# A change to a kernel

A Trainium2 kernel in Tile for eight cores. Each change is traced through the code before it is run; then its result is given, and at the end why.

## The inputs

From the reference program:

~~~python
kernel_name = 'mk_seq_preln_d1_jaxref_r4_62671c'
~~~

The reference program's inputs, by name, type and shape, before any split over the cores:

~~~text
L0_attn_x: bfloat16 [16, 512, 256]
L0_attn_A_log: bfloat16 [256, 16]
L0_attn_D_param: bfloat16 [256]
L0_attn_W_x: bfloat16 [96, 256]
L0_attn_W_dt: bfloat16 [256, 64]
L0_attn_b_dt: bfloat16 [256]
L0_ffn_sim_matrix: bfloat16 [256, 16]
L0_ffn_gates: bfloat16 [16]
L0_ffn_q_proj: bfloat16 [16, 256, 64]
L0_ffn_k_proj: bfloat16 [16, 256, 64]
L0_ffn_v_proj: bfloat16 [16, 256, 64]
L0_ffn_o_proj: bfloat16 [16, 64, 256]
~~~

## The kernel

This version passes the check below. Lines that stand in the diff are not repeated here, as marked.

~~~python
from concourse import mybir
import concourse.bass as bass
F = mybir.ActivationFunctionType
ALU = mybir.AluOpType
AX = mybir.AxisListType
BF = mybir.dt.bfloat16
F16 = mybir.dt.float16
F32 = mybir.dt.float32
U32 = mybir.dt.uint32
EPS = 1e-5
NS, L, D = 2, 512, 256
NT = NS * L // 128
NE, HD = 16, 64
NST = 16
def input_shard_spec():
    return {"L0_attn_x": (("core_a", "core_b", "hbm"), None, None)}
def kernel(tc, ins, outs):
    nc = tc.nc
    v, act, pe, gp = nc.vector, nc.scalar, nc.tensor, nc.gpsimd
    x_in = ins["L0_attn_x"]
    out = outs[0]
    from contextlib import ExitStack
    with ExitStack() as ctx:
        cst = ctx.enter_context(tc.sbuf_pool(name="cst", bufs=1))
        shr = ctx.enter_context(tc.sbuf_pool(name="shr", bufs=1))
        big2 = ctx.enter_context(tc.sbuf_pool(name="big2", bufs=2))
        wk = ctx.enter_context(tc.sbuf_pool(name="wk", bufs=2))
        sm = ctx.enter_context(tc.sbuf_pool(name="sm", bufs=4))
        ps_b = ctx.enter_context(tc.psum_pool(name="ps_b", bufs=2))
        ps_y = ctx.enter_context(tc.psum_pool(name="ps_y", bufs=2))
        ps_p = ctx.enter_context(tc.psum_pool(name="ps_p", bufs=2))
        ps_m = ctx.enter_context(tc.psum_pool(name="ps_m", bufs=2))
        dram = ctx.enter_context(tc.tile_pool(name="dr", bufs=1, space=bass.MemoryType.DRAM))
# ... lines 34 to 62 stand in the diff
                cs = slice(k * 128, (k + 1) * 128)
                nc.sync.dma_start(out=dst[:, :, 0, :], in_=ins["L0_ffn_q_proj"][:, cs, :].rearrange("e c d -> c e d"))
                nc.sync.dma_start(out=dst[:, :, 1, :], in_=ins["L0_ffn_k_proj"][:, cs, :].rearrange("e c d -> c e d"))
# ... lines 66 to 73 stand in the diff
        v.tensor_copy(identb[:], ident[:])
        cmask = cst.tile([128, 128], BF, name="cmask")
        gp.memset(cmask[:], 0.0)
# ... lines 77 to 97 stand in the diff
        xn = cst.tile([128, NT, D], H16, name="xn")
        xnT = cst.tile([128, 2, NS * L], H16, name="xnT")
        bcT = cst.tile([96, NS * L], H16, name="bcT")
        btd = cst.tile([128, NT, NST], F32, name="btd")
# ... lines 102 to 297 stand in the diff
            v.scalar_tensor_tensor(msk[:], lg[:], 0.0, msk[:], ALU.is_gt, ALU.max)
            ws = sm.tile([128, 1], F32, name="ws")
            rw = sm.tile([128, NE], F32, name="rw")
# ... lines 301 to 358 stand in the diff
                cc.wait_inc(recv, 16, acquire=[ev[:]])
# ... lines 360 to 393 stand in the diff
~~~

## The check

Each version is built for the chip and then run in the instruction-level simulator with its race detector on. The run must end, and the outputs must be finite and agree with the reference within bounds. A version can fail by a data race, a semaphore race, a deadlock, NaN or inf, wrong values, a read of memory that it has not written, or a refusal by the build. The simulator fills memory that was never written with NaN and refuses most reads of bytes that still belong to an earlier tile. Tile gives a tile its slot at its first write; tiles of one tag take their slots in the order in which the code first writes them, while other ready work may be reordered; a deadlock over slots is found when the kernel is built.

## Change 1, to the kernel above

~~~diff
--- before.py
+++ after.py
@@ -34,29 +34,31 @@
         def bank(pool, name, dt=F32):
             n = 512 if dt == F32 else 1024
             return pool.tile([128, n], dt, name=name)
+        ET = mybir.EngineType
+        ctx.enter_context(tc.manual_schedule(engines={ET.PE, ET.DVE, ET.Activation, ET.Pool}))
         H16 = F16
         xs = cst.tile([128, NT, D], BF, name="xs")
         xv = x_in.rearrange("s (j p) d -> p j s d", p=128)
         xsv = xs[:].rearrange("p (j s) d -> p j s d", s=2)
+        wx_s = cst.tile([96, D], BF, name="wx_s")
+        wdt_s = cst.tile([128, 2, 64], BF, name="wdt_s")
+        wdtT = cst.tile([65, D], BF, name="wdtT")
+        alog = cst.tile([128, 2, NST], BF, name="alog")
+        dpar = cst.tile([128, 2], BF, name="dpar")
+        sim = cst.tile([128, 2, NE], BF, name="sim")
+        gat = cst.tile([128, NE], BF, name="gat")
+        wall = cst.tile([128, 2, 3072], BF, name="wall")
+        wo = cst.tile([128, 8, D], BF, name="wo")
         nc.sync.dma_start(out=xsv[:, 0], in_=xv[:, 0])
-        wx_s = cst.tile([96, D], BF, name="wx_s")
-        nc.scalar.dma_start(out=wx_s[:], in_=ins["L0_attn_W_x"][:, :])
-        wdt_s = cst.tile([128, 2, 64], BF, name="wdt_s")
-        nc.scalar.dma_start(out=wdt_s[:], in_=ins["L0_attn_W_dt"].rearrange("(k p) r -> p k r", p=128))
+        nc.sync.dma_start(out=wx_s[:], in_=ins["L0_attn_W_x"][:, :])
+        nc.sync.dma_start(out=wdt_s[:], in_=ins["L0_attn_W_dt"].rearrange("(k p) r -> p k r", p=128))
+        nc.sync.dma_start(out=alog[:], in_=ins["L0_attn_A_log"].rearrange("(k p) n -> p k n", p=128))
+        nc.sync.dma_start(out=wdtT[64:65, :], in_=ins["L0_attn_b_dt"][:].unsqueeze(0))
         for j in range(1, 4):
             nc.sync.dma_start(out=xsv[:, j], in_=xv[:, j])
-        wdtT = cst.tile([65, D], BF, name="wdtT")
-        nc.scalar.dma_start(out=wdtT[64:65, :], in_=ins["L0_attn_b_dt"][:].unsqueeze(0))
-        alog = cst.tile([128, 2, NST], BF, name="alog")
-        nc.scalar.dma_start(out=alog[:], in_=ins["L0_attn_A_log"].rearrange("(k p) n -> p k n", p=128))
-        dpar = cst.tile([128, 2], BF, name="dpar")
-        nc.scalar.dma_start(out=dpar[:], in_=ins["L0_attn_D_param"].rearrange("(k p) -> p k", p=128))
-        sim = cst.tile([128, 2, NE], BF, name="sim")
-        nc.scalar.dma_start(out=sim[:], in_=ins["L0_ffn_sim_matrix"].rearrange("(k p) e -> p k e", p=128))
-        gat = cst.tile([128, NE], BF, name="gat")
-        nc.scalar.dma_start(out=gat[:], in_=ins["L0_ffn_gates"][:].partition_broadcast(128))
-        wall = cst.tile([128, 2, 3072], BF, name="wall")
-        wo = cst.tile([128, 8, D], BF, name="wo")
+        nc.sync.dma_start(out=dpar[:], in_=ins["L0_attn_D_param"].rearrange("(k p) -> p k", p=128))
+        nc.sync.dma_start(out=sim[:], in_=ins["L0_ffn_sim_matrix"].rearrange("(k p) e -> p k e", p=128))
+        nc.sync.dma_start(out=gat[:], in_=ins["L0_ffn_gates"][:].partition_broadcast(128))
         def load_big():
             for k in range(2):
                 dst = wall[:, k, 0:2048].rearrange("p (e s d) -> p e s d", e=NE, s=2)
@@ -66,8 +68,11 @@
                 dv = wall[:, k, 2048:3072].rearrange("p (e d) -> p e d", e=NE)
                 nc.sync.dma_start(out=dv, in_=ins["L0_ffn_v_proj"][:, cs, :].rearrange("e c d -> c e d"))
             nc.sync.dma_start(out=wo[:], in_=ins["L0_ffn_o_proj"].rearrange("(g two) d c -> (two d) g c", two=2))
+        act.preload_act_table_set("natural_log_exp_and_others")
         ones = cst.tile([128, 128], H16, name="ones")
         v.memset(ones[:], 1.0)
+        epst = cst.tile([128, 1], F32, name="epst")
+        v.memset(epst[:], EPS)
         identb = cst.tile([128, 128], BF, name="identb")
         ident = cst.tile([128, 128], H16, name="ident")
         gp.affine_select(out=ident[:], in_=ones[:], pattern=[[-1, 128]], compare_op=ALU.is_equal, fill=0.0, base=0, channel_multiplier=1)
@@ -77,21 +82,16 @@
         gp.affine_select(out=cmask[:], in_=cmask[:], pattern=[[-1, 128]], compare_op=ALU.is_ge, fill=-1e30, base=0, channel_multiplier=1)
         iota = cst.tile([128, NE], F32, name="iota")
         gp.iota(iota[:], pattern=[[1, NE]], base=0, channel_multiplier=0, allow_small_or_imprecise_dtypes=True)
-        nhalf = cst.tile([128, 16], F32, name="nhalf")
-        v.memset(nhalf[:], -0.5)
-        phalf = cst.tile([128, 16], F32, name="phalf")
-        v.memset(phalf[:], 0.5)
         dlT = cst.tile([65, NS * L], H16, name="dlT")
         gp.memset(dlT[64:65, :], 1.0)
+        a0 = shr.tile([128, 2, 2, NST, 128], H16, name="a0", tag="shr")
+        a1 = cst.tile([128, 2, 6, NST, 128], H16, name="a1")
+        a_t = {}
+        for i in range(NT):
+            a_t[i] = (a0, i) if i < 2 else (a1, i - 2)
+        for k in range(2):
+            gp.memset(a0[:, k, :, :, 0:1], 0.0)
         wxT = cst.tile([128, 2, 96], BF, name="wxT")
-        pt = bank(ps_m, "misc", BF)
-        for k in range(2):
-            pe.transpose(pt[:, k * 128:k * 128 + 96], wx_s[:, k * 128:(k + 1) * 128], identb[0:96, 0:96])
-        act.copy(wxT[:], pt[:, 0:256].rearrange("p (k c) -> p k c", k=2)[:, :, 0:96])
-        pt = bank(ps_m, "misc", BF)
-        for k in range(2):
-            pe.transpose(pt[0:64, k * 128:(k + 1) * 128], wdt_s[:, k, :], identb[:])
-        act.copy(wdtT[0:64, :], pt[0:64, 0:256])
         st = cst.tile([128, NT, 6], F32, name="st")
         mv = cst.tile([128, NT, 2], F32, name="mv")
         rs = cst.tile([128, NT], F32, name="rs")
@@ -102,196 +102,215 @@
         dtT = cst.tile([128, 2, NS * L], F32, name="dtT")
         u = cst.tile([128, NT, D], H16, name="u")
         cdr = dram.tile([NST, NS * L], H16, name="cdr")
-        cbs = {}
-        def load_c(j):
-            cb = big2.tile([128, NST, 256], H16, name="cb")
-            d = nc.sync.dma_start(out=cb[:], in_=cdr[:, j * 256:j * 256 + 256].partition_broadcast(128))
-            cbs[j] = cb
-            return d
-        def prologue(i0, i1):
-            n = i1 - i0
-            for i in range(i0, i1):
-                v.bn_stats(st[:, i, :], xs[:, i, :])
-                v.bn_aggr(mv[:, i, :], st[:, i, :])
-            v.tensor_scalar(rs[:, i0:i1], mv[:, i0:i1, 1], EPS, None, ALU.add)
-            gp.tensor_tensor(rs[:, i0:i1], rs[:, i0:i1], nhalf[:, 0:n], ALU.pow)
-            for i in range(i0, i1):
-                v.tensor_scalar(xn[:, i, :], xs[:, i, :], mv[:, i, 0:1], rs[:, i:i + 1], ALU.subtract, ALU.mult)
-            for q in range(i0, i1, 2):
-                pt = bank(ps_m, "misc", H16)
-                for i in (q, q + 1):
-                    for k in range(2):
-                        pe.transpose(pt[:, k * 256 + (i - q) * 128:k * 256 + (i - q) * 128 + 128], xn[:, i, k * 128:(k + 1) * 128], ident[:])
-                act.copy(xnT[:, :, q * 128:(q + 2) * 128], pt[:, 0:512].rearrange("p (k t) -> p k t", k=2))
-            pp = bank(ps_p, "pp")
-            tl = slice(i0 * 128, i1 * 128)
-            nt = n * 128
-            for k in range(2):
-                pe.matmul(pp[0:96, 0:nt], wxT[:, k, :], xnT[:, k, tl], start=k == 0, stop=k == 1)
-            act.copy(dlT[0:64, tl], pp[0:64, 0:nt])
-            act.copy(bcT[64:96, tl], pp[64:96, 0:nt])
-            nc.sync.dma_start(out=cdr[:, tl], in_=bcT[80:96, tl])
-            pbt = bank(ps_m, "misc")
-            for i in range(i0, i1):
-                for k in range(2):
-                    pe.matmul(pbt[:, (i - i0) * 16:(i - i0) * 16 + 16], xnT[:, k, i * 128:(i + 1) * 128], wxT[:, k, 64:80], start=k == 0, stop=k == 1)
-            act.copy(btd[:, i0:i1, :], pbt[:, 0:n * 16].rearrange("p (j n) -> p j n", n=16))
-            if n == 2:
-                pd = bank(ps_p, "pp")
-                for k in range(2):
-                    pe.matmul(pd[:, k * 256:k * 256 + 256], wdtT[:, k * 128:(k + 1) * 128], dlT[:, tl], start=True, stop=True)
-                act.activation(dtT[:, :, tl], pd[:].rearrange("p (k t) -> p k t", k=2), F.Softplus)
-            else:
-                for k in range(2):
-                    pd = bank(ps_p, "pp")
-                    pe.matmul(pd[:, 0:nt], wdtT[:, k * 128:(k + 1) * 128], dlT[:, tl], start=True, stop=True)
-                    act.activation(dtT[:, k, tl], pd[:, 0:nt], F.Softplus)
-            for q in range(i0, i1, 2):
-                pd = bank(ps_p, "pp")
-                for i in (q, q + 1):
-                    pe.matmul(pd[:, (i - q) * 256:(i - q + 1) * 256], dlT[:, i * 128:(i + 1) * 128], wdtT[:, :], start=True, stop=True)
-                dtt = wk.tile([128, 2, D], F32, name="dtt", bufs=1)
-                act.activation(dtt[:], pd[:].rearrange("p (q d) -> p q d", q=2), F.Softplus)
-                v.tensor_tensor(u[:, q:q + 2, :], dtt[:], xn[:, q:q + 2, :], ALU.mult)
-        a_t = {}
-        def exps(i0, i1, k, n0, n1):
-            for n in range(n0, n1):
-                dst, off = a_t[i0]
-                if i0 == 0:
-                    act.activation(dst[:, k, :, n, 1:128], dtT[:, k, 0:256].rearrange("p (i t) -> p i t", i=2)[:, :, 1:128], F.Exp, scale=aneg[:, k, n:n + 1])
-                else:
-                    act.activation(dst[:, k, :, n, 1:128], dtT[:, k, i0 * 128:i1 * 128].rearrange("p (i t) -> p i t", i=i1 - i0)[:, :, 1:128], F.Exp, scale=aneg[:, k, n:n + 1])
-        prologue(0, 2)
         aneg = cst.tile([128, 2, NST], F32, name="aneg")
-        act.activation(aneg[:], alog[:], F.Exp)
-        v.tensor_scalar(aneg[:], aneg[:], -1.0, None, ALU.mult)
-        a0 = shr.tile([128, 2, 2, NST, 128], H16, name="a0", tag="shr")
-        a1 = cst.tile([128, 2, 6, NST, 128], H16, name="a1")
-        for i in range(2):
-            a_t[i] = (a0, i)
-        for i in range(2, NT):
-            a_t[i] = (a1, i - 2)
-        for k in range(2):
-            gp.memset(a0[:, k, :, :, 0:1], 0.0)
-            gp.memset(a1[:, k, :, :, 0:1], 0.0)
         afirst = cst.tile([128, 2, 6, NST], F32, name="afirst")
-        d = load_c(0)
-        with tc.issue_after(d.ins):
-            load_big()
-        exps(0, 2, 0, 0, 16)
         diagD = cst.tile([128, 2, 128], H16, name="diagD")
-        for k in range(2):
-            v.tensor_scalar(diagD[:, k, :], ident[:], dpar[:, k:k + 1], None, ALU.mult)
         ost = cst.tile([128, NT, D], BF, name="ost")
         qT = cst.tile([64, NS * L], BF, name="qT")
         kT = cst.tile([64, NS * L], BF, name="kT")
         vv = cst.tile([128, NT, HD], BF, name="vv")
         kTv = kT[:].rearrange("p (j s t) -> p j s t", s=2, t=128)
-        fixs, dgbs, yps = {}, {}, {}
         simN = cst.tile([128, 2, NE], H16, name="simN")
         sg = cst.tile([128, NE], F32, name="sg")
-        def ffn_consts():
-            act.activation(sg[:], gat[:], F.Tanh, scale=0.5)
-            v.tensor_scalar(sg[:], sg[:], 0.5, 0.5, ALU.mult, ALU.add)
-            sq32 = cst.tile([128, 2, NE], F32, name="sq32")
-            v.tensor_tensor(sq32[:], sim[:], sim[:], ALU.mult)
-            ones32 = cst.tile([128, 128], F32, name="ones32")
-            gp.memset(ones32[:], 1.0)
-            pn = bank(ps_m, "misc")
-            for k in range(2):
-                pe.matmul(pn[:, 0:NE], ones32[:], sq32[:, k, :], start=k == 0, stop=k == 1)
-            rinve = cst.tile([128, NE], F32, name="rinve")
-            v.tensor_copy(rinve[:], pn[:, 0:NE])
-            gp.tensor_tensor(rinve[:], rinve[:], phalf[:], ALU.pow)
-            v.tensor_scalar(rinve[:], rinve[:], 1e-12, None, ALU.max)
-            v.reciprocal(rinve[:], rinve[:])
-            for k in range(2):
-                v.tensor_tensor(simN[:, k, :], sim[:, k, :], rinve[:], ALU.mult)
-        def diag(dst, col):
-            gp.affine_select(out=dst, in_=col.unsqueeze(2).to_broadcast([128, NST, 128]), pattern=[[0, NST], [-1, 128]], compare_op=ALU.is_equal, fill=0.0, base=0, channel_multiplier=1)
-        def scan_k(tiles, k):
-            for i in tiles:
-                if k == 0:
-                    dgb = wk.tile([128, NST, 128], H16, name="dgb")
-                    diag(dgb[:], btd[:, i, :])
-                    dgbs[i] = dgb
-            hs = {i: wk.tile([128, NST, 128], H16, name="h", bufs=5) for i in tiles}
+        cbs, dgbs, yps, fixs, hs = {}, {}, {}, {}, {}
+        def load_c(j):
+            cb = big2.tile([128, NST, 256], H16, name="cb")
+            cbs[j] = cb
+            return nc.sync.dma_start(out=cb[:], in_=cdr[:, j * 256:j * 256 + 256].partition_broadcast(128))
+        def rsqrt(dst, src, bias):
+            act.activation(dst, src, F.Ln, bias=bias)
+            act.activation(dst, dst, F.Exp, scale=-0.5)
+        def ln_stats(i0, i1):
+            for i in range(i0, i1):
+                v.bn_stats(st[:, i, :], xs[:, i, :])
+            for i in range(i0, i1):
+                v.bn_aggr(mv[:, i, :], st[:, i, :])
+            rsqrt(rs[:, i0:i1], mv[:, i0:i1, 1], epst[:])
+        def ln_apply(i0, i1):
+            for i in range(i0, i1):
+                v.tensor_scalar(xn[:, i, :], xs[:, i, :], mv[:, i, 0:1], rs[:, i:i + 1], ALU.subtract, ALU.mult)
+        def ln_tr(q):
+            pt = bank(ps_m, "misc", H16)
+            for i in (q, q + 1):
+                for k in range(2):
+                    pe.transpose(pt[:, k * 256 + (i - q) * 128:k * 256 + (i - q) * 128 + 128], xn[:, i, k * 128:(k + 1) * 128], ident[:])
+            act.copy(xnT[:, :, q * 128:(q + 2) * 128], pt[:, 0:512].rearrange("p (k t) -> p k t", k=2))
+        def proj_x(i0, i1, eng):
+            n = i1 - i0
+            tl = slice(i0 * 128, i1 * 128)
+            pp = bank(ps_p, "pp")
+            for k in range(2):
+                pe.matmul(pp[0:96, 0:n * 128], wxT[:, k, :], xnT[:, k, tl], start=k == 0, stop=k == 1)
+            pbt = bank(ps_m, "misc")
+            for i in range(i0, i1):
+                for k in range(2):
+                    pe.matmul(pbt[:, (i - i0) * 16:(i - i0) * 16 + 16], xnT[:, k, i * 128:(i + 1) * 128], wxT[:, k, 64:80], start=k == 0, stop=k == 1)
+            act.copy(dlT[0:64, tl], pp[0:64, 0:n * 128])
+            eng(bcT[64:96, tl], pp[64:96, 0:n * 128])
+            nc.sync.dma_start(out=cdr[:, tl], in_=bcT[80:96, tl])
+            eng(btd[:, i0:i1, :], pbt[:, 0:n * 16].rearrange("p (j n) -> p j n", n=16))
+        def sp_T(q):
+            tl = slice(q * 128, q * 128 + 256)
+            pd = bank(ps_p, "pp")
+            for k in range(2):
+                pe.matmul(pd[:, k * 256:k * 256 + 256], wdtT[:, k * 128:(k + 1) * 128], dlT[:, tl], start=True, stop=True)
+            act.activation(dtT[:, :, tl], pd[:].rearrange("p (k t) -> p k t", k=2), F.Softplus)
+        dtts = {}
+        def sp_u(q):
+            pd = bank(ps_p, "pp")
+            for i in (q, q + 1):
+                pe.matmul(pd[:, (i - q) * 256:(i - q + 1) * 256], dlT[:, i * 128:(i + 1) * 128], wdtT[:, :], start=True, stop=True)
+            dtt = wk.tile([128, 2, D], F32, name="dtt", bufs=2)
+            act.activation(dtt[:], pd[:].rearrange("p (q d) -> p q d", q=2), F.Softplus)
+            dtts[q] = dtt
+        def mk_u(q):
+            v.tensor_tensor(u[:, q:q + 2, :], dtts[q][:], xn[:, q:q + 2, :], ALU.mult)
+        def exp_n(i0, i1, k, n):
+            dst, off = a_t[i0]
+            act.activation(dst[:, k, off:off + i1 - i0, n, 1:128], dtT[:, k, i0 * 128:i1 * 128].rearrange("p (i t) -> p i t", i=i1 - i0)[:, :, 1:128], F.Exp, scale=aneg[:, k, n:n + 1])
+        def diag(dst, col, e=gp, m=NST):
+            if e is gp:
+                gp.affine_select(out=dst, in_=col.unsqueeze(2).to_broadcast([128, m, 128]), pattern=[[0, m], [-1, 128]], compare_op=ALU.is_equal, fill=0.0, base=0, channel_multiplier=1)
+            else:
+                e.tensor_tensor(dst, identb[:].unsqueeze(1).to_broadcast([128, m, 128]), col.unsqueeze(2).to_broadcast([128, m, 128]), ALU.mult)
+        def mk_dgb(i):
+            dgb = wk.tile([128, NST, 128], H16, name="dgb")
+            diag(dgb[:], btd[:, i, :])
+            dgbs[i] = dgb
+        ln_stats(0, 2)
+        act.activation(aneg[:], alog[:], F.Exp)
+        ln_apply(0, 2)
+        v.tensor_scalar(aneg[:], aneg[:], -1.0, None, ALU.mult)
+        pt = bank(ps_m, "misc", BF)
+        for k in range(2):
+            pe.transpose(pt[:, k * 128:k * 128 + 96], wx_s[:, k * 128:(k + 1) * 128], identb[0:96, 0:96])
+        v.tensor_copy(wxT[:], pt[:, 0:256].rearrange("p (k c) -> p k c", k=2)[:, :, 0:96])
+        ln_tr(0)
+        pt = bank(ps_m, "misc", BF)
+        for k in range(2):
+            pe.transpose(pt[0:64, k * 128:(k + 1) * 128], wdt_s[:, k, :], identb[:])
+        v.tensor_copy(wdtT[0:64, :], pt[0:64, 0:256])
+        proj_x(0, 2, v.tensor_copy)
+        act.preload_act_table_set("softplus")
+        sp_T(0)
+        sp_u(0)
+        act.preload_act_table_set("natural_log_exp_and_others")
+        mk_dgb(0)
+        mk_dgb(1)
+        for k in range(2):
+            gp.memset(a1[:, k, :, :, 0:1], 0.0)
+        d = load_c(0)
+        with tc.issue_after(d.ins):
+            load_big()
+        mk_u(0)
+        for k in range(2):
+            v.tensor_scalar(diagD[:, k, :], ident[:], dpar[:, k:k + 1], None, ALU.mult)
+        for n in range(NST):
+            exp_n(0, 2, 0, n)
+        order = []
+        for k in range(2):
             for g in range(4):
-                for i in tiles:
-                    ad, off = a_t[i]
-                    av = ad[:, k, off]
-                    fix = fixs.get((i, k))
-                    h = hs[i]
-                    pb = bank(ps_b, "pb")
-                    pe.matmul(pb[:], u[:, i, k * 128:(k + 1) * 128], dgbs[i][:, 4 * g:4 * g + 4, :], start=True, stop=fix is None)
-                    if fix is not None:
-                        pe.matmul(pb[:].rearrange("p (n t) -> p n t", n=4)[:, :, 0], ident[:], fix[:, 4 * g:4 * g + 4], start=False, stop=True)
-                    v.tensor_tensor_scan(h[:, 4 * g:4 * g + 4, :].rearrange("p n t -> p (n t)"), av[:, 4 * g:4 * g + 4, :].rearrange("p n t -> p (n t)"), pb[:], 0.0, ALU.mult, ALU.add)
-            for i in tiles:
-                h = hs[i]
-                if i + 2 < NT:
-                    fix = sm.tile([128, NST], H16, name="fix", bufs=6)
-                    v.tensor_tensor(fix[:].unsqueeze(2), afirst[:, k, i, :].unsqueeze(2), h[:, :, 127:128], ALU.mult)
-                    fixs[(i + 2, k)] = fix
-                if k == 0:
-                    yp = bank(ps_y, "yp")
-                    yps[i] = yp
-                    pe.matmul(yp[:, 0:D], identb[:], xs[:, i, :], start=True, stop=False)
-                    for kk in range(2):
-                        pe.matmul(yp[:, kk * 128:(kk + 1) * 128], xnT[:, kk, i * 128:(i + 1) * 128], diagD[:, kk, :], start=False, stop=False)
-                yp = yps[i]
-                hc = h
-                ct = cbs[i // 2][:, :, (i % 2) * 128:(i % 2) * 128 + 128]
-                for (e, n0, n1) in ((gp, 0, 8), (gp, 8, 16)):
-                    e.tensor_tensor(hc[:, n0:n1, :], h[:, n0:n1, :], ct[:, n0:n1, :], ALU.mult)
-                for n in range(NST):
-                    pe.matmul(yp[:, k * 128:(k + 1) * 128], hc[:, n, :], ident[:], start=False, stop=(k == 1 and n == NST - 1))
-        F_ = {}
-        def ffn_a(i):
+                order += [(0, k, g), (1, k, g)]
+        for i in range(2, NT):
+            for k in range(2):
+                for g in range(4):
+                    order.append((i, k, g))
+        pbs = {}
+        def emit_pb(sl):
+            i, k, g = order[sl]
+            fix = fixs.get((i, k))
+            pb = bank(ps_b, "pb")
+            pe.matmul(pb[:], u[:, i, k * 128:(k + 1) * 128], dgbs[i][:, 4 * g:4 * g + 4, :], start=True, stop=fix is None)
+            if fix is not None:
+                pe.matmul(pb[:].rearrange("p (n t) -> p n t", n=4)[:, :, 0], ident[:], fix[:, 4 * g:4 * g + 4], start=False, stop=True)
+            pbs[sl] = pb
+        def emit_scan(sl):
+            i, k, g = order[sl]
+            if g == 0:
+                hs[(i, k)] = wk.tile([128, NST, 128], H16, name="h", bufs=5)
+            h = hs[(i, k)]
+            ad, off = a_t[i]
+            v.tensor_tensor_scan(h[:, 4 * g:4 * g + 4, :].rearrange("p n t -> p (n t)"), ad[:, k, off, 4 * g:4 * g + 4, :].rearrange("p n t -> p (n t)"), pbs[sl][:], 0.0, ALU.mult, ALU.add)
+            if g == 3 and i + 2 < NT:
+                fix = sm.tile([128, NST], H16, name="fix", bufs=6)
+                v.tensor_tensor(fix[:].unsqueeze(2), afirst[:, k, i, :].unsqueeze(2), h[:, :, 127:128], ALU.mult)
+                fixs[(i + 2, k)] = fix
+        def cmul(i, k, n0, n1, e):
+            h = hs[(i, k)]
+            ct = cbs[i // 2][:, :, (i % 2) * 128:(i % 2) * 128 + 128]
+            e.tensor_tensor(h[:, n0:n1, :], h[:, n0:n1, :], ct[:, n0:n1, :], ALU.mult)
+        def ymm(i, k, n0, n1):
+            h = hs[(i, k)]
+            if k == 0 and n0 == 0:
+                yp = bank(ps_y, "yp")
+                yps[i] = yp
+                pe.matmul(yp[:, 0:D], identb[:], xs[:, i, :], start=True, stop=False)
+                for kk in range(2):
+                    pe.matmul(yp[:, kk * 128:(kk + 1) * 128], xnT[:, kk, i * 128:(i + 1) * 128], diagD[:, kk, :], start=False, stop=False)
+            yp = yps[i]
+            for n in range(n0, n1):
+                pe.matmul(yp[:, k * 128:(k + 1) * 128], h[:, n, :], ident[:], start=False, stop=(k == 1 and n == NST - 1))
+        def ffn(i):
+            j, s = i // 2, i % 2
+            last = i == NT - 1
             yp = yps[i]
             st2 = sm.tile([128, 6], F32, name="st2")
             mv2 = sm.tile([128, 2], F32, name="mv2")
             v.bn_stats(st2[:], yp[:, 0:D])
             v.bn_aggr(mv2[:], st2[:])
+            yield
             r2 = sm.tile([128, 1], F32, name="r2")
-            v.tensor_scalar(r2[:], mv2[:, 1:2], EPS, None, ALU.add)
-            gp.tensor_tensor(r2[:], r2[:], nhalf[:, 0:1], ALU.pow)
-            x1 = wk.tile([128, D], BF, name="x1")
+            rsqrt(r2[:], mv2[:, 1:2], epst[:])
+            x1 = wk.tile([128, D], BF, name="x1", bufs=3)
             act.copy(x1[:], yp[:, 0:D])
+            yield
             xn2 = wk.tile([128, D], H16, name="xn2")
             v.tensor_scalar(xn2[:], yp[:, 0:D], mv2[:, 0:1], r2[:], ALU.subtract, ALU.mult)
             rn = sm.tile([128, 1], F32, name="rn")
             v.scalar_tensor_tensor(rn[:], mv2[:, 1:2], r2[:], r2[:], ALU.mult, ALU.mult)
             v.tensor_scalar(rn[:], rn[:], float(D), 1e-24, ALU.mult, ALU.max)
-            gp.tensor_tensor(rn[:], rn[:], nhalf[:, 0:1], ALU.pow)
+            yield
             pt = bank(ps_m, "misc", H16)
             for k in range(2):
                 pe.transpose(pt[:, k * 128:(k + 1) * 128], xn2[:, k * 128:(k + 1) * 128], ident[:])
+            yield
             x2T = wk.tile([128, 2, 128], H16, name="x2T")
             act.copy(x2T[:], pt[:, 0:256].rearrange("p (k t) -> p k t", k=2))
+            rsqrt(rn[:], rn[:], 0.0)
+            yield
+            qa = wk.tile([128, 3072], BF, name="qa")
+            pps = {}
+            def proj(c):
+                pps[c] = bank(ps_p, "pp")
+                for k in range(2):
+                    pe.matmul(pps[c][:], x2T[:, k, :], wall[:, k, c * 512:(c + 1) * 512], start=k == 0, stop=k == 1)
+            def evac(c, e=act.copy):
+                e(qa[:, c * 512:(c + 1) * 512], pps[c][:])
             pl = bank(ps_m, "misc")
             for k in range(2):
                 pe.matmul(pl[:, 0:NE], x2T[:, k, :], simN[:, k, :], start=k == 0, stop=k == 1)
+            proj(0)
+            yield
             lg = sm.tile([128, NE], F32, name="lg")
             v.scalar_tensor_tensor(lg[:], pl[:, 0:NE], rn[:], sg[:], ALU.mult, ALU.subtract)
-            qa = wk.tile([128, 3072], BF, name="qa")
-            for c in range(6):
-                pp = bank(ps_p, "pp")
-                for k in range(2):
-                    pe.matmul(pp[:], x2T[:, k, :], wall[:, k, c * 512:(c + 1) * 512], start=k == 0, stop=k == 1)
-                act.copy(qa[:, c * 512:(c + 1) * 512], pp[:])
             m8 = sm.tile([128, 8], F32, name="m8")
             i8 = sm.tile([128, 8], U32, name="i8")
             v.max(m8[:], lg[:])
-            v.max_index(i8[:], m8[:], lg[:])
-            ina = sm.tile([128, 1], U32, name="ina")
-            v.tensor_scalar(ina[:], m8[:, 0:1], 0.0, None, ALU.is_le)
+            evac(0)
+            proj(1)
             nm = sm.tile([128, 1], F32, name="nm")
             v.tensor_scalar(nm[:], m8[:, 0:1], -1.0, 0.0, ALU.mult, ALU.min)
             gl = sm.tile([128, NE], F32, name="gl")
             v.tensor_scalar(gl[:], lg[:], 0.0, None, ALU.max)
+            yield
+            v.max_index(i8[:], m8[:], lg[:])
+            ina = sm.tile([128, 1], U32, name="ina")
+            v.tensor_scalar(ina[:], m8[:, 0:1], 0.0, None, ALU.is_le)
             ew = sm.tile([128, NE], F32, name="ew")
             act.activation(ew[:], gl[:], F.Exp, bias=nm[:])
+            evac(1)
+            proj(2)
+            yield
             msk = sm.tile([128, NE], F32, name="msk")
             v.tensor_scalar(msk[:], iota[:], i8[:, 1:2], ina[:], ALU.is_equal, ALU.mult)
             v.scalar_tensor_tensor(msk[:], iota[:], i8[:, 0:1], msk[:], ALU.is_equal, ALU.max)
@@ -301,58 +320,84 @@
             v.scalar_tensor_tensor(rw[:], ew[:], 1.0, msk[:], ALU.mult, ALU.mult, accum_out=ws[:])
             v.reciprocal(ws[:], ws[:])
             v.tensor_scalar(rw[:], rw[:], ws[:], None, ALU.mult)
+            evac(2)
+            proj(3)
             dgw = wk.tile([128, NE, 128], BF, name="dgw")
-            diag(dgw[:], rw[:])
-            F_[i] = (x1, qa, dgw)
-        def ffn_b(i):
-            j, s = i // 2, i % 2
-            x1, qa, dgw = F_[i]
+            if last:
+                diag(dgw[:, 0:8, :], rw[:, 0:8], m=8)
+                diag(dgw[:, 8:16, :], rw[:, 8:16], e=v, m=8)
+            else:
+                diag(dgw[:], rw[:])
+            yield
+            evac(3, v.tensor_copy if last else act.copy)
+            proj(4)
+            yield
+            evac(4)
+            proj(5)
+            yield
+            evac(5, v.tensor_copy if last else act.copy)
+            yield
             pq = bank(ps_m, "misc")
             for e in range(NE):
                 pe.matmul(pq[:, 0:128], qa[:, e * 128:(e + 1) * 128], dgw[:, e, :], start=e == 0, stop=e == NE - 1)
+            yield
             ti = slice(i * 128, (i + 1) * 128)
             act.mul(qT[:, ti], pq[0:64, 0:128], 0.125)
             act.copy(kT[:, ti], pq[64:128, 0:128])
             pv = bank(ps_m, "misc")
             for e in range(NE):
                 pe.matmul(pv[:, 0:HD], dgw[:, e, :], qa[:, 2048 + e * HD:2048 + (e + 1) * HD], start=e == 0, stop=e == NE - 1)
-            act.copy(vv[:, i, :], pv[:, 0:HD])
+            yield
             nk = (j + 1) * 128
             sc = bank(ps_m, "misc")
             pe.matmul(sc[:, 0:nk], qT[:, ti], kTv[:, 0:j + 1, s, :], start=True, stop=False)
             pe.matmul(sc[:, nk - 128:nk], identb[:], cmask[:], start=False, stop=True)
+            act.copy(vv[:, i, :], pv[:, 0:HD])
+            yield
             mx = sm.tile([128, 1], F32, name="mx")
             v.tensor_reduce(mx[:], sc[:, 0:nk], AX.X, ALU.max, negate=True)
             pr = wk.tile([128, L], BF, name="pr")
             rsum = sm.tile([128, 1], F32, name="rsum")
             act.activation(pr[:, 0:nk], sc[:, 0:nk], F.Exp, bias=mx[:], accum_out=rsum[:])
+            yield
             v.reciprocal(rsum[:], rsum[:])
             pt = bank(ps_m, "misc", BF)
             for b in range(j + 1):
                 pe.transpose(pt[:, b * 128:(b + 1) * 128], pr[:, b * 128:(b + 1) * 128], identb[:])
+            yield
             prT = wk.tile([128, L], BF, name="prT")
             v.tensor_copy(prT[:, 0:nk], pt[:, 0:nk])
+            yield
             pa = bank(ps_m, "misc")
             for b in range(j + 1):
                 pe.matmul(pa[:, 0:HD], prT[:, b * 128:(b + 1) * 128], vv[:, 2 * b + s, :], start=b == 0, stop=b == j)
+            yield
             at = wk.tile([128, HD], BF, name="at")
             act.mul(at[:], pa[:, 0:HD], rsum[:])
-            mx_t = wk.tile([128, 8, 128], BF, name="mx_t")
+            yield
+            mx_t = wk.tile([128, 8, 128], BF, name="mx_t", bufs=1)
             dgv = dgw[:].rearrange("p (g two) t -> p g two t", two=2)
+            pms = []
             for hf in range(2):
                 pm = bank(ps_m, "misc")
                 for two in range(2):
                     pe.matmul(pm[two * 64:two * 64 + 64, :], at[:], dgv[:, 4 * hf:4 * hf + 4, two, :], start=True, stop=True)
-                act.copy(mx_t[:, 4 * hf:4 * hf + 4, :], pm[:].rearrange("p (g t) -> p g t", g=4))
+                pms.append(pm)
+            yield
+            for hf in range(2):
+                (v.tensor_copy if last and hf else act.copy)(mx_t[:, 4 * hf:4 * hf + 4, :], pms[hf][:].rearrange("p (g t) -> p g t", g=4))
+            yield
             po = bank(ps_p, "pp")
             pe.matmul(po[:, 0:D], identb[:], x1[:], start=True, stop=False)
             for g in range(8):
                 pe.matmul(po[:, 0:D], mx_t[:, g, :], wo[:, g, :], start=False, stop=g == 7)
+            yield
             act.copy(ost[:, i, :], po[:, 0:D])
         ov = out.rearrange("(r s) (j p) d -> p j r s d", s=NS, p=128)
+        ev7 = cst.tile([128, 8, 1, D], BF, name="ev7")
         def gather(i0, i1):
             n = i1 - i0
-            ev = shr.tile([128, 8, n, D], BF, name="ev", tag="shr")
+            ev = ev7 if i1 == NT else shr.tile([128, 8, n, D], BF, name="ev", tag="shr")
             with tc.collective(replica_groups=[list(range(8))], shared_outs=[ev[:]], sems=1) as cc:
                 (recv,) = cc.sems
                 cc.remote_dma_broadcast_einops(ev[:].rearrange("p r j d -> p r (j d)"), ost[:, i0:i1, :].rearrange("p j d -> p (j d)"), remote_sem=recv, repeat="R p f -> S p R f")
@@ -360,34 +405,109 @@
             for q in range(n):
                 i = i0 + q
                 nc.sync.dma_start(out=ov[:, i // 2, :, i % 2, :], in_=ev[:, :, q, :])
-        prologue(2, 6)
-        prologue(6, 8)
-        exps(0, 2, 1, 0, 16)
-        for k in range(2):
-            dfirst = dtT[:, k, 256:1024].rearrange("p (i t) -> p i t", t=128)[:, :, 0:1]
-            v.tensor_tensor(afirst[:, k], dfirst.to_broadcast([128, 6, NST]), aneg[:, k, :].unsqueeze(1).to_broadcast([128, 6, NST]), ALU.mult)
-        act.activation(afirst[:], afirst[:], F.Exp)
-        scan_k([0, 1], 0)
-        ffn_consts()
-        scan_k([0, 1], 1)
-        load_c(1)
-        exps(2, 8, 0, 0, 16)
-        scan_k([2], 0)
-        ffn_a(0)
-        exps(2, 8, 1, 0, 16)
-        scan_k([2], 1)
-        ffn_b(0)
-        load_c(2)
-        scan_k([3], 0); ffn_a(1); scan_k([3], 1); ffn_b(1)
-        gather(0, 2)
-        scan_k([4], 0); ffn_a(2); scan_k([4], 1); ffn_b(2)
-        load_c(3)
-        scan_k([5], 0); ffn_a(3); scan_k([5], 1); ffn_b(3)
-        gather(2, 4)
-        ffn_a(4); scan_k([6], 0); ffn_b(4); scan_k([6], 1); ffn_a(5)
-        scan_k([7], 0); ffn_b(5); ffn_a(6)
-        gather(4, 6)
-        scan_k([7], 1); ffn_b(6)
-        gather(6, 7)
-        ffn_a(7); ffn_b(7)
-        gather(7, 8)
+        ev_at = {}
+        def at(sl, fn, *a):
+            ev_at.setdefault(sl, []).append((fn, a))
+        def ffn_consts():
+            act.activation(sg[:], gat[:], F.Exp, scale=-1.0)
+            v.tensor_scalar(sg[:], sg[:], 1.0, None, ALU.add)
+            v.reciprocal(sg[:], sg[:])
+            sq32 = cst.tile([128, 2, NE], F32, name="sq32")
+            v.tensor_tensor(sq32[:], sim[:], sim[:], ALU.mult)
+            ones32 = cst.tile([128, 128], F32, name="ones32")
+            v.memset(ones32[:], 1.0)
+            pn = bank(ps_m, "misc")
+            for k in range(2):
+                pe.matmul(pn[:, 0:NE], ones32[:], sq32[:, k, :], start=k == 0, stop=k == 1)
+            rinve = cst.tile([128, NE], F32, name="rinve")
+            v.tensor_scalar(rinve[:], pn[:, 0:NE], 1e-24, None, ALU.max)
+            rsqrt(rinve[:], rinve[:], 0.0)
+            for k in range(2):
+                v.tensor_tensor(simN[:, k, :], sim[:, k, :], rinve[:], ALU.mult)
+        def exps(i0, i1, k, n0, n1):
+            for n in range(n0, n1):
+                exp_n(i0, i1, k, n)
+        def mk_afirst():
+            for k in range(2):
+                dfirst = dtT[:, k, 256:1024].rearrange("p (i t) -> p i t", t=128)[:, :, 0:1]
+                v.tensor_tensor(afirst[:, k], dfirst.to_broadcast([128, 6, NST]), aneg[:, k, :].unsqueeze(1).to_broadcast([128, 6, NST]), ALU.mult)
+            act.activation(afirst[:], afirst[:], F.Exp)
+        at(0, ln_stats, 2, 5)
+        at(1, ln_stats, 5, 8)
+        at(2, ln_apply, 2, 5)
+        at(3, ln_apply, 5, 8)
+        for q in (2, 4, 6):
+            at(2 + q // 2, ln_tr, q)
+        at(5, proj_x, 2, 6, act.copy)
+        at(6, proj_x, 6, 8, act.copy)
+        at(6, exps, 0, 2, 1, 0, 16)
+        at(7, act.preload_act_table_set, "softplus")
+        for q in (2, 4, 6):
+            at(7, sp_T, q)
+            at(7, sp_u, q)
+            at(7 + q // 2, mk_u, q)
+        at(7, act.preload_act_table_set, "natural_log_exp_and_others")
+        at(7, mk_afirst)
+        at(8, load_c, 1)
+        at(9, ffn_consts)
+        for n in range(16):
+            at(8 + n // 4, exps, 2, 4, 0, n, n + 1)
+            at(12 + n // 4, exps, 2, 4, 1, n, n + 1)
+        for n in range(32):
+            at(17 + n // 2, exps, 4, 8, n // 16, n % 16, n % 16 + 1)
+        for i in range(2, NT):
+            at(8 * i - 5, mk_dgb, i)
+        at(20, load_c, 2)
+        at(36, load_c, 3)
+        gens = []
+        done = []
+        LAG = 3
+        TICKS = 2
+        waiting = []
+        def start_ffn(i):
+            waiting.append(i)
+        def tick():
+            if waiting and len(gens) < 2 and (not gens or gens[-1][2] >= 12):
+                i = waiting.pop(0)
+                gens.append([i, ffn(i), 0])
+            for gi in list(gens):
+                try:
+                    next(gi[1])
+                    gi[2] += 1
+                except StopIteration:
+                    gens.remove(gi)
+                    i = gi[0]
+                    if i in (1, 3, 5):
+                        gather(i - 1, i + 1)
+                    elif i >= 6:
+                        gather(i, i + 1)
+        NSL = len(order)
+        emit_pb(0)
+        for sl in range(NSL):
+            i, k, g = order[sl]
+            if sl + 1 < NSL:
+                emit_pb(sl + 1)
+            emit_scan(sl)
+            if i == NT - 1 and k == 1:
+                e = v if g >= 2 else gp
+                cmul(i, k, 4 * g, 4 * g + 4, e)
+                at(sl + 1, ymm, i, k, 4 * g, 4 * g + 4)
+            elif g % 2 == 1:
+                cmul(i, k, 4 * g - 4, 4 * g + 4, gp)
+                at(min(sl + LAG, NSL - 2), ymm, i, k, 4 * g - 4, 4 * g + 4)
+            if k == 1 and g == 3:
+                at(sl + LAG + 1 if i < NT - 1 else sl + 1, start_ffn, i)
+            evs = ev_at.pop(sl, [])
+            h = (len(evs) + 1) // 2
+            for fn, a in evs[:h]:
+                fn(*a)
+            tick()
+            for fn, a in evs[h:]:
+                fn(*a)
+            for _ in range(1 + (len(waiting) > 0)):
+                tick()
+        for sl in sorted(ev_at):
+            for fn, a in ev_at[sl]:
+                fn(*a)
+        while gens or waiting:
+            tick()
~~~

### Trace

**Step 1. The hunks in order.**
- Hunk 1: `manual_schedule` for PE, DVE, Activation and Pool; small `cst` tiles move up; their loads go from `nc.scalar` to `nc.sync`.
- Hunk 2: table preload; new `epst`.
- Hunk 3: `nhalf` and `phalf` go; `a0`, `a1`, `a_t` move up; the weight transposes move down.
- Hunk 4: `prologue`, `scan_k`, `ffn_a`, `ffn_b` become small functions, a 64-entry `order`, and a generator `ffn(i)`; `dtt` gets bufs 2, `x1` 3, `mx_t` 1.
- Hunk 5: the rest of `ffn`; new `ev7`.
- Hunk 6: the call list becomes an event table `at(sl, fn)` and a tick loop.

**Step 2. What order does the code now fix?** The four compute engines are under `tc.manual_schedule`, so trace order is the order on each of them. A consumer must therefore be written after its producer, and a tile's first write must not wait on a reader that stands behind it on a blocked path.

**Step 3. Space.** Per partition, padded to 32 B.
- `cst`: `a1` 49152, `wall` 12288, `dtT` 8192; `xs`, `wo`, `xn`, `xnT`, `u`, `ost`, `ev7` at 4096 each (28672); `bcT`, `dlT`, `qT`, `kT` 8192; the remaining small tiles 7040. Sum 113536.
- `shr` 16384 (`a0` is the largest of its tag) and `cb` 16384: 146304.
- `wk`: `h` 20480, `qa` 12288, `dgb` 8192, `dgw` 8192, `dtt` 4096, `pr` 2048, `prT` 2048, `mx_t` 2048, `x1` 1536, `xn2` 1024, `x2T` 1024, `at` 256: 63232, giving 209536.
- `sm`: 672 × 4 plus `fix` 192: 2880, giving 212416.

The Trainium skill's SBUF page leaves about 208 KiB, 212992 bytes, after the descriptor scratch. It fits with a few hundred bytes to spare. PSUM is 4 pools × 2 banks = 8.

**Step 4. Does `ps_m` jam with two generators alive?** Number the stretches between yields S0 to S23. The second generator starts when `gens[-1][2] >= 12`, so at distance 12 A's S12 runs with B's S0. Misc tiles are written at S3, S5, S12, S13, S14, S16, S18 and S20 (two). At distance 12, A's `pms` at S20 meet B at S8; B's `pl` was read at S6 and `pa` at S19, so both slots are free. At distance 15, B's `pl` (S5) follows `pms` in the same tick and waits for the first copy of S21. That copy is on ACT, one tick later, and nothing before it on ACT needs PE work behind `pl`. At distance 17 B's `pt` waits the same way. No cycle appears.

**Step 5. `pp`, `yp`, `h`.** `po` (S22) takes the bank whose `evac` was in the previous stage. `yp` of tile 2 is first written at slot 17 + 3 = 20; `ffn(0)` starts at slot 18 and its last read of `yp` (S2) is traced at slot 19. For later i, the start is at 8i+11 and the next user of the bank comes at 8i+20. `h` turns over five slots with one new tile every four entries, and its last `ymm` trails by three. All have readers traced in time.

**Step 6. Does `mk_dgb(2)` at slot 11 lock Pool?** `dgb` has two slots, so it waits for the last `pb` of tile 0. That is entry 14, traced at iteration 13, after Pool is already blocked. PE work ahead of it includes `ymm` events up to slot 12, which need `cmul` from slots up to 9, all ahead of `mk_dgb(2)` on Pool. The `pb` bank needs scan 12, whose `a0` half comes from `exps` at slot 6. Pool is released.

**Step 7. `dtt`.** At slot 7, `sp_u(6)` waits for the slot of `dtts[2]`, read by `mk_u(2)` at slot 8 on DVE. DVE work ahead of it is the `afirst` multiply, which needs `sp_T(6)` (ahead of `sp_u(6)` on ACT), and scan 8, whose `pb` is traced at iteration 7 before the events. No lock.

**Step 8. Who writes `afirst` before the first `fix`?** The reading line is inside `emit_scan`:
`if g == 3 and i + 2 < NT:` then `v.tensor_tensor(fix[:].unsqueeze(2), afirst[:, k, i, :].unsqueeze(2), h[:, :, 127:128], ALU.mult)`.

`order` begins with `order += [(0, k, g), (1, k, g)]` over k, then g: entries 0 and 1 are g = 0, 2 and 3 are g = 1, 4 and 5 are g = 2, and entry 6 is (0, 0, 3), entry 7 is (1, 0, 3). So iteration 6 traces a DVE read of `afirst[:, 0, 0, :]`, and iteration 7 one of `afirst[:, 0, 1, :]`.

The only writes of `afirst` are in `mk_afirst`, and its only call is `at(7, mk_afirst)`. Events of slot 7 run after `emit_scan(7)` in that iteration. Both reads therefore precede the first write.

**Step 9. Could another line or a reordering save it?** The declaration `afirst = cst.tile([128, 2, 6, NST], F32, name="afirst")` writes nothing, and no memset touches it. `mk_afirst` reads `dtT[:, k, 256:1024]`, which is first written by `sp_T(2)`, `sp_T(4)` and `sp_T(6)`, also slot 7, so the data does not exist earlier. A read traced before a write makes the later write wait for the read, not the reverse; DVE order is fixed besides. In the version before, the `afirst` writes stood ahead of `scan_k([0, 1], 0)`. The read meets bytes that nobody wrote, on every schedule.

**Step 10. Remaining reads.** The k = 1 fixes (entries 14, 15) come after slot 7. `cbs[1]` is loaded at slot 8 and used by `cmul` at 17. `simN` and `sg` are written at slot 9, used from slot 20. `a1` for tiles 2 and 3 is filled at slots 8 to 15 and scanned from 16. `start_ffn(7)` at 64 follows its last `ymm` in the same list. Pool gets no PSUM operand: its inputs are `btd`, `rw`, `h` and `cb`, all SBUF.

**Step 11. Weighing.** Space and slots hold. The finding of Step 8 is certain: entries 6 and 7 multiply by an `afirst` never written. With NaN fill it would spread through `fix` into the `pb` of tiles 2 and 3, but the unwritten read itself is met first. The forecast is an uninitialised read, with a builder refusal of a tile read before its slot or a NaN report as less likely labels.

Verdict before the run: it reads memory that it has not written, or goes out of bounds (chance of passing: 3 in 100).

### Result

The version read memory that it had not written, or went out of bounds.

~~~text
concourse.bass_interp.WorkerFailure: Worker process crashed during simulation: 1 (exit code 1), 2 (exit code 1), 3 (exit code 1), 4 (exit code 1), 5 (exit code 1), 6 (exit code 1), 7 (exit code 1), 8 (exit code 1)
Worker 1 raised RuntimeError: Attempt to read data for sbuf tensor afirst_180 (id: 36) accessed memory that's uninitialized
(The other workers' errors are in this exception's `raised`, and on stderr.)
~~~

## Trying a fix

Step 8 found it: the uninitialised `afirst_180` is the tile that the `fix` multiply reads at entries 6 and 7, before `mk_afirst` at slot 7. A repair must keep the raw last column of `h` and scale it later, when `emit_pb` first needs it.

~~~diff
--- before.py
+++ after.py
@@ -220,4 +220,6 @@
             i, k, g = order[sl]
             fix = fixs.get((i, k))
+            if fix is not None and g == 0:
+                v.tensor_tensor(fix[:], fix[:], afirst[:, k, i - 2, :], ALU.mult)
             pb = bank(ps_b, "pb")
             pe.matmul(pb[:], u[:, i, k * 128:(k + 1) * 128], dgbs[i][:, 4 * g:4 * g + 4, :], start=True, stop=fix is None)
@@ -232,8 +234,9 @@
             ad, off = a_t[i]
             v.tensor_tensor_scan(h[:, 4 * g:4 * g + 4, :].rearrange("p n t -> p (n t)"), ad[:, k, off, 4 * g:4 * g + 4, :].rearrange("p n t -> p (n t)"), pbs[sl][:], 0.0, ALU.mult, ALU.add)
-            if g == 3 and i + 2 < NT:
-                fix = sm.tile([128, NST], H16, name="fix", bufs=6)
-                v.tensor_tensor(fix[:].unsqueeze(2), afirst[:, k, i, :].unsqueeze(2), h[:, :, 127:128], ALU.mult)
-                fixs[(i + 2, k)] = fix
+            if g % 2 == 1 and i + 2 < NT:
+                if g == 1:
+                    fixs[(i + 2, k)] = sm.tile([128, NST], H16, name="fix", bufs=6)
+                n0 = 4 * g - 4
+                v.tensor_copy(fixs[(i + 2, k)][:, n0:n0 + 8].unsqueeze(2), h[:, n0:n0 + 8, 127:128])
         def cmul(i, k, n0, n1, e):
             h = hs[(i, k)]
~~~

The first `afirst` read moves to `emit_pb(16)` in iteration 15, after slot 7. Copying each half before its `cmul` also cures a hidden fault: at g = 3 the old line read `h[:, 0:8]` already multiplied in place by C. Both operands keep their precision and no space is added. The seventh `fix`, at entry 25, reuses a slot last read by entry 19, so no lock appears. Some untested part of the large rewrite may still fail. Chance of passing: 82 in 100.

The patched version passed the check.

The run confirms that with the raw columns copied first and scaled in `emit_pb` at `g == 0`, no unwritten read is left; the patched version was not run on a chip. It cures the fault and keeps the event table. It gives up the single `fix` multiply at g = 3 for two copies and a later multiply. The forecast's hidden fault follows from the printed `cmul` order, but no run tested the half copies alone. The "must" before the patch is too strong for the unwritten read: a write of the `afirst` bytes read at entries 6 and 7, with its own inputs already written, traced ahead of `emit_scan(6)` would remove it. Only the in-place multiply requires that the raw column be taken first.

## Why change 1 failed

A read needs a producer written ahead of it: a write that the code traces later waits for the read, with or without manual order.

A second rule bears on the same line: a value that an in-place multiply overwrites has to be taken first. In the failing version `cmul` at g = 1 changes `h[:, 0:8]` before g = 3 reads it; formerly `scan_k` made `fix` ahead of its `e.tensor_tensor` into `hc`.

On a chip the early multiply would take whatever SBUF held, and those `fix` values would enter `pb` of tiles 2 and 3, giving wrong output.

The trace in hindsight. The forecast was right, by the true cause. Step 8 decided it, and Step 9 closed the escape through reordering.

Step 3's sums recount: 113536, 146304, 209536, 212416, leaving a few hundred bytes below about 208 KiB; its "remaining small tiles 7040" rests partly on tiles whose sizes are printed across the diff, and the build evidently accepted the total, since simulation began. Step 6's entry 14 and iteration 13 recount, as do the k = 1 entries 14 and 15 of Step 10.

Step 1 misplaces two lines: the removed `def ffn_b(i):` and the `mx_t` tile with `bufs=1` stand in hunk 5, not hunk 4; nothing later rests on this. Step 5's start at 8i+11 does not hold for the last tile, whose `start_ffn(7)` stands at 64, as Step 10 says. Its "one new tile every four entries" holds only from entry 16 on: before that, new `h` tiles come in pairs, at entries 0 and 1 and at 8 and 9. Step 10 lists remaining reads by their writers only and so passes over `cmul`, which rewrites half of `h` before the `fix` line reads it. Its list of Pool inputs also leaves out `ones` and `cmask`, which are in SBUF too.

A deadlock over slots is found when the kernel is built, and the failing version was built and reached simulation, so its own build already answers the slot doubts of Steps 4 to 7. The patched version keeps every pool size and the tick order, allocates `fix` at g = 1, and runs to its end.

To carry over. When a kernel is recast as an event table, under manual scheduling or not, list for each tile the slot of its first reader and of the writer of the bytes read there, and check whether events of a slot run before or after that slot's main instruction. Do the same for each in-place update: a reader that wants the old value has to be written ahead of it.
